# A change to a kernel

A Trainium2 kernel in raw Bass. Each change is traced through the code before it is run; then its result is given, and at the end why.

## The inputs

The reference program's inputs, by name, type and shape:

~~~text
L0_attn_x: float32 [2, 1024, 128]
L0_attn_Wq: float32 [128, 128]
L0_attn_bq: float32 [128]
L0_attn_Wk: float32 [128, 128]
L0_attn_bk: float32 [128]
L0_attn_Wv: float32 [128, 128]
L0_attn_bv: float32 [128]
L0_attn_Wo: float32 [128, 128]
L0_attn_bo: float32 [128]
L0_ffn_router_w: float32 [128, 8]
L0_ffn_router_b: float32 [8]
L0_ffn_expert_up: float32 [8, 512, 128]
L0_ffn_expert_down: float32 [8, 128, 512]
L1_attn_norm_w: float32 [128]
L1_attn_x_proj_w: float32 [136, 128]
L1_attn_dt_proj_w: float32 [128, 8]
L1_attn_dt_proj_b: float32 [128]
L1_attn_A_log: float32 [128, 64]
L1_attn_D: float32 [128]
L1_attn_out_proj_w: float32 [128, 128]
L1_ffn_w_router: float32 [128, 8]
L1_ffn_b_router: float32 [8]
L1_ffn_w1: float32 [8, 128, 256]
L1_ffn_b1: float32 [8, 256]
L1_ffn_w2: float32 [8, 256, 128]
L1_ffn_b2: float32 [8, 128]
~~~

## The kernel

This version passes the check below. Parts that the changes do not touch are left out, as marked.

~~~python
from contextlib import ExitStack
import numpy as np
import concourse.bass as bass
from concourse import mybir
ACT = mybir.ActivationFunctionType
ALU = mybir.AluOpType
AX = mybir.AxisListType
F32 = mybir.dt.float32
F32R = mybir.dt.float32r
BF16 = mybir.dt.bfloat16
I32 = mybir.dt.int32
U32 = mybir.dt.uint32
P = 128
D = 128
B, S = 2, 1024
T = B * S
NT = T // P
TB = 512
NTB = T // TB
# ... lines 20 to 26 left out
HR = 64
HP = P // HR
# ... lines 29 to 33 left out
ST_ = S // P
SCALE = HD ** -0.5
MASKED = -1e30
STATE = 64
RANK = 8
CHUNK = 64
RMS_EPS = 1e-6
NM = S // CHUNK
NSTEP = CHUNK
TU = 4
TC = 8
NC = NSTEP // TC
NUN = NSTEP // TU
W = NM * D
HALF = W // 2
RG = 4
KR = 12
RUNS = ((0, 3), (3, 2), (5, 1))
DG = 10
NDG = -(-D // DG)
DBK = 512 // (NM * TU)
BKU = D // DBK
NPART = 3
YP = 2
TI = 4
NI = NSTEP // TI
# ... lines 60 to 84 left out
def build(nc, t_in, scratch, out):
    with ExitStack() as ctx:
# ... lines 87 to 117 left out
        xpw = sb("xpw", [P, RANK + 2 * STATE])
        xpb = sb("xpb", [P, 3 * STATE])
# ... lines 120 to 124 left out
        alog = sb("alog", [P, STATE])
        apart = sb("apart", [P, NPART, STATE], BF16)
# ... lines 127 to 153 left out
        arena = sb("arena", [P, ARENA])
# ... lines 155 to 157 left out
            assert top[0] <= ARENA, top[0]
            return arena[:, top[0] - n:top[0]]
        def at(a0, n):
            assert a0 + n <= ARENA
            return arena[:, a0:a0 + n]
        wup = at(GW0, E * F0).rearrange("p (e f) -> p e f", e=E)
        wdn = at(GW0 + E * F0, E * F0).rearrange("p (e c d) -> p e c d", e=E, d=D)
        stage_f = at(SIDE0, 4096)
        table = at(SIDE0 + 4096, ST_ * D)
        cos, sin = [table[:, n * ST_ * D // 2:(n + 1) * ST_ * D // 2].rearrange("p (i f) -> p i f", i=ST_) for n in range(2)]
        maskf = at(SIDE0 + 4096 + ST_ * D, 2 * P).rearrange("p (a b) -> p a b", a=2)
        kept = SIDE0
        gxt = [at(a0, NTG * D).rearrange("p (i d) -> p i d", d=D) for a0 in (2 * S, 19072)]
        gyg = [at(a0, TOP * HT * D).rearrange("p (k i d) -> p k i d", k=TOP, d=D) for a0 in (SIDE0, 19072 + NTG * D)]
        ghT = at(SIDE0 + 2048, 2 * F0).rearrange("p (a f) -> p a f", a=2)
# ... lines 173 to 178 stand in the diff
        yt = xt
        yg = at(16128, B * HT * D).rearrange("p (b i d) -> p b i d", b=B, d=D)
        hT = at(18176, 2 * F1).rearrange("p (a c n) -> p a c n", a=2, c=F1 // P)
        hrow = at(SIDE0 + 3328, 2 * F1).rearrange("p (a f) -> p a f", a=2)
        xsT = at(SIDE0 + 3840, 2 * P).rearrange("p (a n) -> p a n", a=2)
        up1s = [at(a0, E * F1).rearrange("p (e f) -> p e f", e=E) for a0 in (24320, 4096)]
        dn1s = [at(a0 + E * F1, E * F1).rearrange("p (e c d) -> p e c d", e=E, c=F1 // P) for a0 in (24320, 4096)]
        top[0] = 0
        kzf = carve(2 * T)
        qzf = carve(2 * T)
        qkf = carve(NT * 2 * D)
        qk = qkf.rearrange("p (i c d) -> p i c d", c=2, d=D)
        probT = qkf.rearrange("p (s h q) -> p s h q", s=2, h=HG)
        vflat = carve(T + P)
# ... lines 193 to 210 left out
        czf = carve(2 * TU * NM * 32)
        cz = czf.rearrange("p (s j n) -> p s j n", s=2, j=4)
        aw = carve(D * P // 2).bitcast(BF16).rearrange("p (d n) -> p d n", n=P)
        dts0 = carve(NDG * NM * TC // 2)
# ... lines 215 to 220 left out
        usf = [stage_b[:, n * TI * 4 * D:(n + 1) * TI * 4 * D] for n in (0, 2)]
        bsf = [stage_b[:, n * TI * 4 * P:(n + 1) * TI * 4 * P] for n in (1, 3)]
        us = [f.rearrange("p (t m d) -> p t m d", m=4, d=D) for f in usf]
        bs = [f.rearrange("p (t m n) -> p t m n", m=4, n=P) for f in bsf]
        dts1 = xn[:].rearrange("p i d -> p (i d)")[:, 0:NDG * NM * TC // 2]
        dts = [f.bitcast(BF16).rearrange("p (g n) -> p g n", g=NDG) for f in (dts0, dts1)]
# ... lines 227 to 231 left out
        uparts, bparts = [decayf[1][:, n * NPART * T // 2:(n + 1) * NPART * T // 2].bitcast(BF16).rearrange(
            "p (a n) -> p a n", a=NPART) for n in range(2)]
        dtparts = arena[:, top[0] - 2 * W:top[0] - 2 * W + NPART * T // 2].bitcast(BF16).rearrange(
            "p (k a b n) -> p k a b n", k=NC, a=NPART, b=B)
# ... lines 236 to 246 left out
        apart_step = sem("apart_step")
        alog_exp = sem("alog_exp")
        aw_in = sem("aw_in")
        stored = sem("stored")
        u_out = sem("u_out")
        dt0_out = sem("dt0_out")
        b_out = sem("b_out")
        dt_out = sem("dt_out")
        u_in = [sem("u_in0"), sem("u_in1")]
        b_in = [sem("b_in0"), sem("b_in1")]
        dt_in = [sem("dt_in0"), sem("dt_in1")]
# ... lines 258 to 341 left out
        AT = {k: sem(f"att_{k}") for k in (
            "qkv_done", "qkv_copied", "qkv_taken", "rotated",
            "causal_ready", "pads_ready", "parts", "unit_split", "v_placed", "q_turned0", "q_turned1", "k_turned0", "k_turned1", "returned",
# ... lines 345 to 347 left out
        SC = {k: sem(f"scan_{k}") for k in (
            "rms_ready", "rms_std", "xr_ready", "xr_turned", "xrT_ready", "xn_turned", "xd_ready",
            "zeroed", "lo_done", "loT_ready", "dt_done", "bc_done", "b_rest", "cT_ready", "z_added", "z_ready",
# ... lines 351 to 395 left out
        after = [gelus[1]]
# ... lines 397 to 431 left out
        def _(sp):
# ... lines 433 to 440 left out
            def clear(b):
                for i0, i1 in ((0, 8), (8, 16), (16, NTG)):
                    sp.dma_start(scratch[f"xs{b}"][i0 * P:i1 * P, :].rearrange("(i p) d -> p i d", p=P),
                                 zeros[:, 0:i1 - i0, :]).then_inc(rows_clear[b], 16)
            sp.dma_start(x[:, HT:NT, :], x_dram[:, HT:NT, :]).then_inc(x_in, 16)
            sp.wait_ge(pool_step, 1)
            clear(0)
            for ex in range(0, E, 2):
                sp.dma_start(wup[:, ex:ex + 2], t_in["up0"][:, ex:ex + 2]).then_inc(weights_in, 16)
                sp.dma_start(wdn[:, ex:ex + 2], t_in["dn0"][:, ex:ex + 2]).then_inc(weights_in, 16)
            def gelu_fetch(m, b):
                sp.wait_ge(grows_moved[b], GMOVE * (2 * m + 1))
                if m == 1 and b == 0:
                    sp.wait_ge(AT["max_done"], NSB * NU)
                    sp.wait_ge(AT["st_done"], 2 * NST * (NU - 1))
                if m == 1 and b == 1:
                    sp.wait_ge(AT["proj_added"], NTB)
# ... lines 458 to 463 stand in the diff
                    sp.dma_start(scratch[f"ys{b}"][i0 * P:i1 * P, :].rearrange("(i p) d -> p i d", p=P), gxt[b][:, i0:i1, :]
# ... lines 465 to 470 stand in the diff
            sp.dma_start(rb[1][:], t_in["rb1"].partition_broadcast(P)).then_inc(later_in, 16)
            for dst, name in ((wqkv, "wqkv"), (wo, "wo"), (cos, "cos"), (sin, "sin"), (maskf, "masks")):
                sp.dma_start(dst[:], t_in[name]).then_inc(later_in, 16)
            for n, name in enumerate(("bq", "bk", "bv")):
                sp.dma_start(bqkv[:, n * D:(n + 1) * D], t_in[name].partition_broadcast(P)).then_inc(later_in, 16)
            sp.dma_start(bo[:], t_in["bo"].partition_broadcast(P)).then_inc(later_in, 16)
            for dst, name in ((xpw, "xpw"), (xpb, "xpb"), (dtw, "dtw"), (dtb, "dtb"), (dskip, "dskip"), (opw, "opw"),
                              (alog, "a_log")):
                sp.dma_start(dst[:], t_in[name]).then_inc(later_in, 16)
            sp.dma_start(nw[:], t_in["norm_w"].partition_broadcast(P)).then_inc(later_in, 16)
            gelu_put(0, 0, GSTORES[0:1])
            gelu_fetch(0, 1)
            gelu_put(0, 0, GSTORES[1:])
            gelu_put(0, 1, GSTORES)
            for v in range(NU):
                sp.wait_ge(AT["unit_split"], 2 * v + 2)
                if v >= 2:
                    sp.wait_ge(AT["s_done"], NSB * (v - 1))
                if v >= 3:
                    sp.wait_ge(AT["st_done"], 2 * NST * (v - 2))
# ... lines 491 to 496 stand in the diff
                sp.dma_start(dst, t_in[name]).then_inc(relu_weights_in, 16)
            gelu_put(1, 0, GSTORES[0:2])
            gelu_fetch(1, 1)
            gelu_put(1, 0, GSTORES[2:])
            gelu_put(1, 1, GSTORES)
            def relu_tiles(st):
                m = st["half"] // B
                def fetch(b):
                    sp.wait_ge(rows_moved[b], MOVE * (2 * m + 1))
                    for g, (i0, i1) in enumerate(LOADS):
                        sp.dma_start(xt[:, b, i0:i1, :], scratch[f"xs{b}"][i0 * P:i1 * P, :].rearrange("(i p) d -> p i d", p=P)
                                     ).then_inc(xt_in[b][g], 16)
                def put(b, stores):
                    for i0, i1 in stores:
                        sp.wait_ge(RT["y_copied"], (st["half"] + b) * NTL + i1)
                        sp.dma_start(scratch[f"ys{b}"][i0 * P:i1 * P, :].rearrange("(i p) d -> p i d", p=P), yt[:, b, i0:i1, :]
                                     ).then_inc(ys_in[b], 16)
                fetch(0)
                if st is relus[0]:
                    put(0, STORES)
                    fetch(1)
                else:
                    put(0, STORES[0:2])
                    fetch(1)
                    put(0, STORES[2:])
# ... lines 522 to 585 stand in the diff
                    sp.wait_ge(SC["in_done"], 3 * TI * (k - 1))
                    fetch_inputs(k)
                    if k % 2 == 0 and k // 2 + 1 < NC:
                        sp.wait_ge(SC["spread_done"], 2 * BKU * (k // 2))
                        fetch_dt(k // 2 + 1)
                sp.wait_ge(SC["in_done"], 3 * NSTEP)
                sp.wait_ge(SC["spread_done"], NUN * BKU)
                for dst, name in ((up1s[1], "up1"), (dn1s[1], "dn1")):
                    sp.dma_start(dst, t_in[name]).then_inc(relu_weights_in, 16)
                sp.wait_ge(SC["yT_ready"], NUN)
                relu_tiles(relus[1])
            for b in range(B):
# ... lines 598 to 604 stand in the diff
        def task_tensor(e, st, what, g):
            if what == "qkv":
                for i in (2 * g, 2 * g + 1):
                    qkv_tile(e, i)
            elif what == "turn":
                n = st["turn"] + g
                e.wait_ge(LN["xn_ready"], st["norm"] + g + 1)
                if not (isinstance(n, int) and n == 0):
                    e.wait_ge(LN["xnT_ready"], n)
                bank = task_bank(st, what, g)
                if bank == 0:
                    e.wait_ge(AT["proj_added"], NTB // B)
                for j in range(TPB):
                    at = xn_flat[:, bass.ds(xn_at(st, g) + j * P, P)]
                    mm = e.transpose(ps[:, bank, j * P:(j + 1) * P], at, ident[:])
# ... lines 620 to 629 left out
            elif what == "gcount":
# ... lines 631 to 634 left out
                to = ps[:, route_bank(st, g), HT * E:(2 * HT + 1) * E]
                e.matmul(to, before_b[:], chosen[:].rearrange("p i e -> p (i e)"), start=True, stop=False)
                for i in range(HT):
                    mm = e.matmul(to[:, (i + 1) * E:], ones_b[:], chosen[:, i:i + 1, :].to_broadcast([P, HT - i, E]),
# ... lines 639 to 651 left out
            elif what == "rcount":
# ... lines 653 to 655 left out
                to = ps[:, 7, HT * E:(2 * HT + 1) * E]
                e.matmul(to, before_b[:], chosen[:].rearrange("p i e -> p (i e)"), start=True, stop=False)
                for i in range(HT):
                    mm = e.matmul(to[:, (i + 1) * E:], ones_b[:], chosen[:, i:i + 1, :].to_broadcast([P, HT - i, E]),
# ... lines 660 to 676 left out
        def gelu_mixture_tensor(e, st, nxt):
# ... lines 678 to 681 left out
            m, of = st["ghalf"] // B, {}
# ... lines 683 to 685 left out
            for s in range(B * NTG + 2):
# ... lines 687 to 704 left out
                if 1 <= s <= B * NTG:
                    n1 = n - 1
                    b1, i1 = divmod(s - 1, NTG)
                    of[s - 1] = e.value_load(gexpert_of[0:1, b1, i1:i1 + 1], min_val=0, max_val=E - 1)
# ... lines 709 to 716 left out
                if s >= 2:
                    n2, ex = n - 2, of[s - 2]
# ... lines 719 to 726 left out
        def relu_mixture_tensor(e, st, nxt):
# ... lines 728 to 734 left out
            m, of = st["half"] // B, {}
# ... lines 736 to 739 left out
            for first, last in runs:
# ... lines 741 to 743 left out
                for s in range(first, last + 3):
# ... lines 745 to 759 left out
                    if first + 1 <= s <= last:
                        n1 = n - 1
                        b1, i1 = divmod(s - 1, NTL)
                        of[s - 1] = e.value_load(expert_of[0:1, b1, i1:i1 + 1], min_val=0, max_val=E - 1)
                        e.wait_ge(RT["xT_ready"], n1 + 1)
                        at_least(e, RT["h_copied"], n1 - 1)
                        e.matmul(ps[:, n1 % 2, 0:F1], xsT[:, n1 % 2, :], up1[:, bass.ds(of[s - 1], 1), :].rearrange("p e f -> p (e f)"),
# ... lines 767 to 774 left out
                    if s >= first + 3:
                        n3, ex = n - 3, of[s - 3]
                        e.wait_ge(RT["relu_done"], n3 + 1)
                        at_least(e, RT["y_copied"], n3)
                        to = ps[:, 4, 0:P]
                        e.matmul(to, ones_b[0:NPART], b2p[0:NPART, bass.ds(ex, 1), :].rearrange("p e d -> p (e d)"), start=True, stop=False)
                        for c in range(nf):
                            mm = e.matmul(to, hT[:, n3 % 2, c, :],
# ... lines 783 to 789 left out
        def unit_tensor(e, items, u, par, first):
            for what, k, n in items:
# ... lines 792 to 808 left out
                elif what == "s":
# ... lines 810 to 819 left out
                    for m, (i, half) in enumerate(group):
                        rows = slice(h % HP * HR, (h % HP + 1) * HR)
                        mm = e.matmul(ps[:, n % 2, m * w:(m + 1) * w], qT[vp][rows, i, h // HP, :],
                                      kT[v % 3][rows, 4 * half:4 * half + w // P, h // HP, :], start=True, stop=True)
                    mm.then_inc(AT["s_done"], 1)
                elif what == "st":
# ... lines 826 to 833 left out
                    for h in range(2):
                        rows = slice(h * HR, (h + 1) * HR)
                        mm = e.matmul(ps[:, 2 + 2 * pair + h, 0:w], kT[v % 3][rows, j, pair, :],
                                      qm[rows, vp, pair, half * 512 + q0:half * 512 + 512], start=True, stop=True)
# ... lines 838 to 903 left out
        def dt_piece(a, g, m2):
            of = (soft if a else zt)[:, g * TB:(g + 1) * TB].rearrange("p (l m k t) -> p m k l t", l=4, m=2, t=TC)
            return of[:, m2, 1:]
        def dt_part(a, g, m2):
            j0 = m2 * 8 + g % 2 * 4
            return dtparts[:, 1:, a, g // 2, j0 * TC:(j0 + 4) * TC].rearrange("p k (l t) -> p k l t", t=TC)
        def dt0_piece(a, b):
            of = (soft if a else zt)[:, b * S:(b + 1) * S].rearrange("p (j m k t) -> p m k j t", j=8, m=2, t=TC)
            return of[:, :, 0]
        def dt0_part(a, b):
            return dtparts[:, 0, a, b, :].rearrange("p (m j t) -> p m j t", m=2, t=TC)
        def unit_of(bank):
            return bank // BKU, bank % BKU
        def spread_bank(e, n):
# ... lines 918 to 924 stand in the diff
                d = q * DBK + j
                nk = KR * min(DG, D - d // DG * DG)
                of = dts[k % 2][0:nk, d // DG, :].rearrange("p (m t) -> p m t", t=TC)
                mm = e.matmul(ps[:, 4 + n % 2, j * 64:(j + 1) * 64], aw[0:nk, d, :],
                              of[:, :, th * TU:(th + 1) * TU], start=True, stop=True)
            mm.then_inc(SC["spread_done"], 1)
# ... lines 931 to 938 stand in the diff
                    mm = e.matmul(ps[:, r, mm_ * D:(mm_ + 1) * D], bs[k % 2][rows, t % TI, mm_, :],
                                  us[k % 2][rows, t % TI, mm_, :], start=True, stop=True)
                    if mm_ == 3 and r >= 1:
                        mm.then_inc(SC["in_done"], 1)
        def state_out(e, t):
            u, t4 = t // TU, t % TU
            if t4 == 0:
                e.wait_ge(SC["c_placed"], 2 * u + 2)
                if u >= 2:
                    e.wait_ge(SC["yT_ready"], u - 1)
            for mh in range(4):
                for ml in range(4):
                    m = 4 * mh + ml
                    mm = e.matmul(ps[32 * ml:32 * ml + 32, 6 + u % 2, 0:D], cz[:, u % 2, ml, (4 * mh + t4) * 32:(4 * mh + t4 + 1) * 32],
# ... lines 953 to 958 left out
        def scan_tensor(e):
# ... lines 960 to 973 left out
            def rows_b(g):
                if g == 0:
                    e.wait_ge(RT["y_copied"], (relus[0]["half"] + B) * NTL)
                if g >= 2:
                    e.wait_ge(SC["b_cast"], NPART * 2)
                for i in range(TPB * g, TPB * (g + 1)):
                    half = STATE * (1 - i // 8)
# ... lines 981 to 983 left out
            def rows_c(g):
# ... lines 985 to 987 left out
                e.matmul(ps[64 * b:64 * b + 64, c_bank(g), :], xpw[:, RANK + STATE:RANK + 2 * STATE],
                         ut[:, g * TB:(g + 1) * TB], start=True, stop=True).then_inc(SC["bc_done"], 1)
            def b_rest(a, g):
                e.wait_ge(SC["b_cast"], B_CASTS.index((a, g)) + 1)
                e.matmul(ps[:, 4 + g % 2, :], minus_b[:], bparts[:, NPART - 1 - a, g * TB:(g + 1) * TB],
                         start=False, stop=True, skip_group_check=True).then_inc(SC["b_rest"], 1)
            def u_rest(a, g):
                e.wait_ge(SC["u_cast"], U_CASTS.index((a, g)) + 1)
                e.matmul(ps[:, g, :], minus_b[:], uparts[:, a, g * TB:(g + 1) * TB],
# ... lines 997 to 1049 left out
            steps_of(3)
            rows_b(2)
            rows_b(3)
            rows_c(2)
            rows_c(3)
            b_rest(0, 2)
            b_rest(0, 3)
            b_rest(1, 2)
            b_rest(1, 3)
            turn_u(2)
            turn_u(3)
            u_rest(0, 2)
            u_rest(0, 3)
            skip(2)
# ... lines 1064 to 1070 stand in the diff
            inputs(e, 0, (0, 1))
            inputs(e, 0, (2, 3))
            ahead = BKU
            for t in range(NSTEP):
                todo = [n for n in range(ahead, ahead + (5 if t < 4 else 4)) if n < NUN * BKU]
                ahead += len(todo)
                for n in todo[0:1]:
                    spread_bank(e, n)
                if t + 1 < NSTEP:
                    e.wait_ge(SC["added"], 3 * t + 1)
                    inputs(e, t + 1, (0, 1))
                for n in todo[1:2]:
                    spread_bank(e, n)
                for n in todo[2:3]:
                    spread_bank(e, n)
# ... lines 1086 to 1116 left out
        def task_scalar(e, st, what, g):
            if what == "rms":
                e.wait_ge(SC["rms_ready"], g + 1)
                half = slice(g * HT, (g + 1) * HT)
# ... lines 1121 to 1236 left out
                e.copy(vall[:, i, :], ps[:, qkv_bank(i), 2 * D:3 * D]).then_inc(AT["qkv_taken"], 1)
        def attention_scalar(e):
            e.sem_inc(AT["exp_done"], 2)
            e.activation(alog[:], alog[:], ACT.Exp).then_inc(alog_exp, 1)
            def go(items, u, par, at, first=False):
                unit_scalar(e, items, u, par, first)
            go.engine = e
            units(go)
            for g in range(EARLY, NTB):
                e.wait_ge(AT["ctxT_turned"], g + 1)
                e.copy(xnT[:, g * TB:(g + 1) * TB], ps[:, g % 2, :]).then_inc(AT["ctxT_ready"], 1)
        def decay_bank(e, n):
            u, q = unit_of(n)
            d0 = q * DBK
# ... lines 1251 to 1258 stand in the diff
            e.wait_ge(SC["spread_done"], n + 1)
            to = decayf[u % 2].rearrange("p (t m d) -> p t m d", t=TU, d=D)[:, :, :, d0:d0 + DBK]
            e.activation(to, ps[:, 4 + n % 2, :].rearrange("p (d m t) -> p t m d", d=DBK, t=TU), ACT.Exp,
                         scale=-1.0).then_inc(SC["decay_ready"], 1)
        def place_c(e, u):
            if u == 0:
                e.wait_ge(SC["cT_ready"], NTB)
            if u >= 2:
                e.wait_ge(SC["y_done"], TU * (u - 1))
            for b in range(B):
                rows = slice(64 * b, 64 * b + 64)
                to = cz[rows, u % 2, :, 16 * b:16 * b + 15 * 33 + 1:33].rearrange("p l (h t) -> p l h t", t=TU)
                of = cT[rows].rearrange("p (h l t) -> p l h t", h=4, l=4)[:, :, :, u * TU:(u + 1) * TU]
                e.copy(to, of).then_inc(SC["c_placed"], 1)
# ... lines 1273 to 1277 left out
        def state_place(e, u):
            e.wait_ge(SC["y_turned"], u + 1)
            to = yT.rearrange("p (b h l m t) -> p b m h l t", b=B, h=2, l=4, m=2)
            of = ps[:, 6 + u % 2, D:2 * D].rearrange("p (l b m h t) -> p b m h l t", l=4, b=B, m=2, h=2)
            for b in range(B):
                for m2 in range(2):
                    ins = e.copy(to[:, b, m2, :, :, u * TU:(u + 1) * TU], of[:, b, m2])
            ins.then_inc(SC["yT_ready"], 1)
        def scan_scalar(e):
# ... lines 1287 to 1308 left out
            def b_cast(a, g):
                e.wait_ge(SC["bc_done"], BCS.index(("b", g)) + 1)
                at_least(e, SC["b_rest"], U_RESTS.index((a - 1, g)) + 1 if a else 0)
                e.copy(bparts[:, NPART - 1 - a, g * TB:(g + 1) * TB], ps[:, 4 + g % 2, :]).then_inc(SC["b_cast"], 1)
            def c_copy(g):
                e.wait_ge(SC["bc_done"], BCS.index(("c", g)) + 1)
                rows, h = slice(64 * (g // 2), 64 * (g // 2) + 64), g % 2
                to = cT[rows].rearrange("p (m h l t) -> p h m l t", m=2, h=2, l=4)
                e.copy(to[:, h], ps[rows, c_bank(g), :].rearrange("p (l m t) -> p m l t", l=4, m=2)).then_inc(SC["cT_ready"], 1)
# ... lines 1318 to 1325 left out
            def u_cast(a, g):
                e.wait_ge(SC["u_turned"], g + 1)
                at_least(e, SC["u_rest"], U_RESTS.index((a - 1, g)) + 1 if a else 0)
                e.copy(uparts[:, a, g * TB:(g + 1) * TB], ps[:, g, :]).then_inc(SC["u_cast"], 1)
# ... lines 1330 to 1380 left out
            e.wait_ge(SC["zeroed"], 1)
# ... lines 1382 to 1423 left out
        def split_heads(e, finish, u, par, at, which):
            full = {c: heads(rot, at + c * T) for c in which}
            if 0 in which:
                e.memset(qpad[:, par, :, :, AT_MAX:AT_MAX + 3], 0.0)
            for a in range(3):
                for c in which:
                    for n in (Q_PARTS, K_PARTS)[c][a]:
                        ins = e.tensor_copy(pads[c][:, par, :, :, n:n + HD], full[c] if a == 0 else rests[c])
                finish(ins)
                if a < 2:
                    for c in which:
                        n = (Q_PARTS, K_PARTS)[c][a][0]
                        ins = e.tensor_tensor(rests[c], full[c] if a == 0 else rests[c],
                                              pads[c][:, par, :, :, n:n + HD], ALU.subtract)
                    finish(ins)
        def rotate(e, then, b):
            half = D // 2
            t1 = qzf[:, 2 * S:2 * S + ST_ * half].rearrange("p (i f) -> p i f", f=half)
            t2 = qzf[:, 3 * S:3 * S + ST_ * half].rearrange("p (i f) -> p i f", f=half)
            tiles = slice(b * ST_, (b + 1) * ST_)
            for c in range(2):
                even, odd = qk[:, tiles, c, 0::2], qk[:, tiles, c, 1::2]
                for part, (ea, oa) in enumerate(((cos, sin), (sin, cos))):
                    e.tensor_tensor(t1, even, ea[:], ALU.mult)
                    then(e.tensor_tensor(t2, odd, oa[:], ALU.mult))
                    then(e.tensor_tensor(rotv[:, c, tiles, part * half:(part + 1) * half], t1, t2, ALU.subtract))
            e.sem_inc(AT["rotated"], 1)
        @block.gpsimd
        def _(e):
# ... lines 1453 to 1458 left out
            def split(u, par, at):
                done = [0]
                def finish(ins):
                    done[0] += 1
                    ins.then_inc(AT["parts"], 1)
                    e.wait_ge(AT["parts"], 5 * (u - 1) + done[0])
# ... lines 1465 to 1492 left out
            def attention_pool(e):
# ... lines 1494 to 1508 left out
                for a in range(NPART):
                    e.tensor_copy(apart[:, NPART - 1 - a, :], alog[:]).then_inc(apart_step, 1)
                    if a < NPART - 1:
                        e.wait_ge(apart_step, 2 * a + 1)
                        e.tensor_tensor(alog[:], alog[:], apart[:, NPART - 1 - a, :], ALU.subtract).then_inc(apart_step, 1)
                        e.wait_ge(apart_step, 2 * a + 2)
                def pool_go(items, u, par, at, first=False):
                    if not first and u < NU:
                        pool_unit(u, par, at)
                pool_go.engine = e
                units(pool_go)
            def scan_pool(e):
                for t in range(1, NSTEP):
                    u, t4 = t // TU, t % TU
                    for n in range(YP):
                        cols = slice(HALF + n * 512, HALF + (n + 1) * 512)
# ... lines 1525 to 1531 stand in the diff
                        e.tensor_tensor(hsf[t % 3][:, cols], decayf[u % 2][:, t4 * W + cols.start:t4 * W + cols.stop],
                                        hsf[(t - 1) % 3][:, cols], ALU.mult).then_inc(SC["pool_multiplied"], 1)
            def clear_pads():
                for words in padf:
                    ins = e.memset(words, 0.0)
                ins.then_inc(AT["pads_ready"], 1)
                e.wait_ge(AT["pads_ready"], 1)
                e.memset(kpad[:, :, :, :, AT_MAX:AT_MAX + 3], 1.0).then_inc(AT["pads_ready"], 1)
                e.memset(causal[:, 0:3 * P], 0.0)
                e.wait_ge(later_in, LATER)
                e.tensor_copy(causal[:, 3 * P:4 * P], maskf[:, 0, :]).then_inc(AT["causal_ready"], 1)
            def bias_parts():
                b2r, bias = b2p[0:NPART].rearrange("p e d -> p (e d)"), b2w.rearrange("p i d -> p (i d)")
                e.wait_ge(bias_in, 16)
                pool_chain(e.tensor_tensor(low_rows[0:NPART], ident[0:NPART, 1:2], ident[0:NPART, 2:3], ALU.add))
                for rows in (low_rows[0:NPART], ident[0:NPART, 2:3]):
                    pool_chain(e.tensor_copy(b2r, bias))
                    pool_chain(e.tensor_tensor(b2r, b2r, rows.to_broadcast([NPART, E * D]), ALU.mult))
# ... lines 1550 to 1552 left out
            def gelu_scatter(m, b):
# ... lines 1554 to 1556 left out
                for k in range(TOP):
                    for i in range(HT):
                        e.indirect_dma_start(scratch[f"xs{b}"], bass.IndirectOffsetOnAxis(ap=gslot_of[:, b, k, i:i + 1], axis=0),
                                             xn[:, b * HT + i, :], None).then_inc(grows_moved[b], 16)
            def gelu_gather(m, b):
                e.wait_ge(gys_in[b], 16 * len(GSTORES) * (m + 1))
                for k in range(TOP):
                    for i in range(HT):
                        e.indirect_dma_start(gyg[b][:, k, i, :], None, scratch[f"ys{b}"],
# ... lines 1566 to 1577 left out
            def relu_scatter(st, b):
                e.wait_ge(RT["slots_ready"], st["half"] + b + 1)
                for i in range(HT):
                    e.indirect_dma_start(scratch[f"xs{b}"], bass.IndirectOffsetOnAxis(ap=slot_of[:, b, i:i + 1], axis=0),
                                         xn[:, b * HT + i, :], None).then_inc(rows_moved[b], 16)
            def relu_gather(m, b):
                e.wait_ge(ys_in[b], 16 * len(STORES) * (m + 1))
                for i in range(HT):
                    e.indirect_dma_start(yg[:, b, i, :], None, scratch[f"ys{b}"],
                                         bass.IndirectOffsetOnAxis(ap=slot_of[:, b, i:i + 1], axis=0)).then_inc(rows_moved[b], 16)
            def relu_mixture_pool(e, st, nxt):
                m = st["half"] // B
                relu_scatter(st, 0)
                if st is relus[0]:
                    gelu_gather(1, 1)
                    relu_gather(0, 0)
                relu_scatter(st, 1)
                if st is relus[0]:
                    for area in (czf, aw):
                        e.memset(area, 0.0).then_inc(SC["zeroed"], 1)
                else:
                    relu_gather(m, 0)
                relu_gather(m, 1)
            e.memset(eps[:], LN_EPS)
            pool_chain(e.memset(zeros, 0.0))
            run_stages(e, attention_pool, scan_pool, gelu_mixture_pool, relu_mixture_pool)
        @block.vector
        def _(e):
            def link(ins):
                chained[0] += 1
                ins.then_inc(chain, 1)
                e.wait_ge(chain, chained[0])
            def task_vector(st, what, g):
                if what in ("rms", "xr"):
                    return scale_vector(what, g)
                if what in ("rpick", "rslots", "rweights", "add"):
                    return route_vector(st, what, g)
# ... lines 1615 to 1639 left out
                elif what == "norm":
# ... lines 1641 to 1648 left out
                    to = (xn_flat, xn_at(st, g))
# ... lines 1650 to 1654 left out
                    for j in range(TPB):
                        ins = e.tensor_scalar(to[0][:, bass.ds(to[1] + j * P, P)], xf[:, bass.ds(g * TB + j * P, P)],
                                              mv[:, j, 0:1], rstd[:, j:j + 1], ALU.subtract, ALU.mult)
                    ins.then_inc(LN["xn_ready"], 1)
            def scale_vector(what, g):
                if what == "rms":
                    half = slice(g * HT, (g + 1) * HT)
# ... lines 1662 to 1829 left out
            def unit_vector(items, u, par, at, first):
                for what, k, n in items:
                    v, vp = u + k, (par + k) % 2
                    if what == "s":
# ... lines 1834 to 1837 left out
                        for m, (i, half) in enumerate(group):
                            at_max = i * HG * 2 + h * 2 + half
                            to, of = maxf[:, at_max:at_max + 1], ps[:, n % 2, m * w:(m + 1) * w]
                            if i // 4 == half:
                                ins = e.tensor_tensor_reduce(masked_s[n % 2][:, m * w:(m + 1) * w], of, causal[:, 4 * P - w:4 * P], 1.0, MASKED,
                                                             ALU.add, ALU.max, to)
                            else:
                                ins = e.tensor_reduce(to, of, AX.X, ALU.max)
# ... lines 1846 to 1866 left out
                    elif what == "oturn":
# ... lines 1868 to 1873 left out
                        b, c0 = at(k) // (ST_ * D), at(k) % (ST_ * D)
                        e.tensor_tensor(
                            ctxv[:, b * ST_ + 4 * n:b * ST_ + 4 * n + 4, c0:c0 + HG * HD].rearrange("p i (h c) -> p i h c", h=HG),
# ... lines 1877 to 1891 left out
            def add_input(t, n):
                banks, cols = ((slice(0, 2), slice(0, HALF)), (2, slice(HALF, HALF + 512)), (3, slice(HALF + 512, W)))[n]
                e.wait_ge(SC["in_done"], 3 * t + n + 1)
                of = ps[:, banks, :].rearrange("p a b -> p (a b)") if n == 0 else ps[:, banks, :]
                to = hsf[t % 3][:, cols]
                if t == 0:
                    e.tensor_copy(to, of).then_inc(SC["added"], 1)
                    return
                if n == 0:
                    e.wait_ge(SC["multiplied"], t)
                else:
                    e.wait_ge(SC["pool_multiplied"], YP * (t - 1) + n)
                e.tensor_tensor(to, to, of, ALU.add).then_inc(SC["added"], 1)
            def decay_state(t):
                u, t4 = t // TU, t % TU
# ... lines 1907 to 1913 stand in the diff
                e.tensor_tensor(hsf[t % 3][:, 0:HALF], decayf[u % 2][:, t4 * W:t4 * W + HALF], hsf[(t - 1) % 3][:, 0:HALF],
                                ALU.mult).then_inc(SC["multiplied"], 1)
            def scan_vector(e):
                st = stage_of["scan"]
                parts = [slice(g * TB, (g + 1) * TB) for g in range(NTB)]
                def z_add(g):
                    e.wait_ge(SC["dt_done"], g + 1)
                    e.tensor_scalar(zt[:, parts[g]], ps[:, g, :], dtb[:, 0:1], None, ALU.add).then_inc(SC["z_added"], 1)
                def dt_first(b):
                    e.wait_ge(SC["dt_ready"], 2 * b + 2)
                    for a in range(NPART):
                        ins = e.tensor_copy(dt0_part(a, b), dt0_piece(a, b))
                        if a < NPART - 1:
                            link(ins)
                            link(e.tensor_tensor(dt0_piece(1, b), dt0_piece(a, b), dt0_part(a, b), ALU.subtract))
                    ins.then_inc(SC["dt0_cast"], 1)
                def b_cast(a, g):
                    e.wait_ge(SC["bc_done"], BCS.index(("b", g)) + 1)
                    at_least(e, SC["b_rest"], U_RESTS.index((a - 1, g)) + 1 if a else 0)
                    e.tensor_copy(bparts[:, NPART - 1 - a, parts[g]], ps[:, 4 + g % 2, :]).then_inc(SC["b_cast"], 1)
                def dt_rest(n, g):
                    e.wait_ge(SC["dt_cast"], DT_CASTS.index((n, g)) + 1)
                    for m2 in range(2):
                        ins = e.tensor_tensor(dt_piece(1, g, m2), dt_piece(n, g, m2), dt_part(n, g, m2), ALU.subtract)
                    ins.then_inc(SC["dt_rest"], 1)
                def dt_sum(g):
                    e.wait_ge(SC["ln_ready"], g + 1)
                    e.wait_ge(SC["z_added"], g + 1)
                    e.scalar_tensor_tensor(out=zt[:, parts[g]], in0=zt[:, parts[g]], scalar=0.0, in1=soft[:, parts[g]],
                                           op0=ALU.max, op1=ALU.add).then_inc(SC["dt_ready"], 1)
                def u_product(g):
                    e.wait_ge(SC["bc_done"], BCS.index(("c", 1 if g < 2 else 3)) + 1)
                    e.wait_ge(SC["dt_ready"], g + 1)
                    e.tensor_tensor(ut[:, parts[g]], zt[:, parts[g]], ut[:, parts[g]], ALU.mult).then_inc(SC["u_ready"], 1)
                def skip_add(g):
                    e.wait_ge(SC["skip_done"], g + 1)
                    e.tensor_tensor(xf[:, parts[g]], xf[:, parts[g]], ps[:, 6 + g % 2, :], ALU.add).then_inc(SC["prep_done"], 1)
# ... lines 1951 to 2021 left out
def kernel(**inputs):
# ... lines 2023 to 2026 left out
    arrays = {
# ... lines 2028 to 2034 left out
        "b1": a("L1_ffn_b1").reshape(E, F1 // P, P).transpose(2, 0, 1),
        "b2": a("L1_ffn_b2").reshape(-1),
        "xpw": a("L1_attn_x_proj_w").T,
        "xpb": np.pad(a("L1_attn_x_proj_w")[RANK:RANK + STATE].T, ((0, 0), (STATE, STATE))),
        "dtw": a("L1_attn_dt_proj_w").T,
        "dtb": a("L1_attn_dt_proj_b").reshape(D, 1), "dskip": a("L1_attn_D").reshape(D, 1),
        "opw": a("L1_attn_out_proj_w").T, "norm_w": a("L1_attn_norm_w"),
        "a_log": a("L1_attn_A_log"),
        "wqkv": np.concatenate([a("L0_attn_Wq"), a("L0_attn_Wk"), a("L0_attn_Wv")], axis=1),
        "bq": a("L0_attn_bq"), "bk": a("L0_attn_bk"), "bv": a("L0_attn_bv"),
        "wo": a("L0_attn_Wo"), "bo": a("L0_attn_bo"),
        **constants(),
    }
    arrays = {f"{k}_dram": np.ascontiguousarray(v) for k, v in arrays.items()}
    nc = bacc.Bacc("TRN2", target_bir_lowering=False, num_devices=1)
# ... lines 2050 to 2057 stand in the diff
    build(nc, t_in, scratch, out)
    r = run(nc, [arrays], core_ids=[0])
    return r.results[0]["out_dram"].reshape(B, S, D)
~~~

## The check

Each version is built for the chip and then run in the instruction-level simulator with its race detector on. The run must end, and the outputs must be finite and agree with the reference within bounds. A version can fail by a data race, a semaphore race, a deadlock, NaN or inf, wrong values, a read of memory that it has not written, or a refusal by the build. The simulator fills memory that was never written with NaN and refuses most reads of bytes that still belong to an earlier tile.

## Change 1, to the kernel above

~~~diff
--- before.py
+++ after.py
@@ -173,6 +173,7 @@
         gwup = at(5120, 2 * F0).rearrange("p (a f) -> p a f", a=2)
         gxT = at(SIDE0 + 3072, 2 * P).rearrange("p (a n) -> p a n", a=2)
         zeros = at(8192, HT * D).rearrange("p (i d) -> p i d", d=D)
+        zeros_b = at(8192, KR * STATE).bitcast(BF16)
         b2w = at(9216, E * D)[0:NPART].rearrange("p (e d) -> p e d", d=D)
         before_f = at(10240, P)
         xt = at(3 * T * 2, B * NTL * D).rearrange("p (b i d) -> p b i d", b=B, d=D)
@@ -458,6 +459,18 @@
                 for g, (i0, i1) in enumerate(GLOADS):
                     sp.dma_start(gxt[b][:, i0:i1, :], scratch[f"xs{b}"][i0 * P:i1 * P, :].rearrange("(i p) d -> p i d", p=P)
                                  ).then_inc(xt_in[b][g], 16)
+            def place_weights():
+                sp.wait_ge(apart_step, 5)
+                sp.wait_ge(stored, 16)
+                for c0, na in RUNS:
+                    for b in range(B):
+                        r0 = 2 * c0 + b
+                        sp.dma_start(scratch["ap"][r0:r0 + 2 * na - 1:2, :, b * STATE:(b + 1) * STATE].rearrange("a d n -> d a n"),
+                                     apart[:, NPART - na:NPART, :]).then_inc(stored, 16)
+            def load_weights():
+                sp.wait_ge(stored, 16 * (1 + B * len(RUNS)))
+                for dg in range(DG):
+                    sp.dma_start(aw[KR * dg:KR * (dg + 1), dg::DG, :], scratch["ap"][:, dg::DG, :]).then_inc(aw_in, 16)
             def gelu_put(m, b, stores):
                 for i0, i1 in stores:
                     sp.wait_ge(GT["y_copied"], (B * m + b) * NTG + i1)
@@ -465,6 +478,8 @@
                                  ).then_inc(gys_in[b], 16)
             gelu_fetch(0, 0)
             clear(1)
+            sp.dma_start(scratch["ap"].rearrange("r d n -> (r d) n").rearrange("(p q) n -> p (q n)", p=P), zeros_b
+                         ).then_inc(stored, 16)
             sp.dma_start(b2w.rearrange("p i d -> p (i d)"), t_in["b2"].partition_broadcast(NPART)).then_inc(bias_in, 16)
             for dst, name in ((rw[1], "rw1"), (b1c, "b1")):
                 sp.dma_start(dst[:], t_in[name]).then_inc(later_in, 16)
@@ -491,6 +506,7 @@
                 for to, pad, turned in ((qT[v % 2], qpad, f"q_turned{v % 2}"), (kT[v % 3], kpad, f"k_turned{v % 2}")):
                     sp.dma_start_transpose(to.rearrange("p i a t -> p (i a) t"),
                                            pad[:, v % 2].rearrange("p i h c -> p (i h c)")).then_inc(AT[turned], 16)
+            place_weights()
             gelu_fetch(1, 0)
             sp.wait_ge(AT["proj_added"], NTB)
             for dst, name in ((up1s[0], "up1"), (dn1s[0], "dn1")):
@@ -522,64 +538,53 @@
                 put(1, STORES)
             relu_tiles(relus[0])
             if "scan" in stage_of:
-                sp.wait_ge(apart_step, 5)
-                sp.dma_start(scratch["ap"].rearrange("a d n -> d a n"), apart[:]).then_inc(stored, 16)
-                sp.wait_ge(stored, 16)
                 sp.wait_ge(SC["zeroed"], 2)
-                for c0, na in RUNS:
-                    for dg in range(DG):
-                        for b in range(B):
-                            r0 = KR * dg + 2 * c0 + b
-                            sp.dma_start(aw[r0:r0 + 2 * na - 1:2, dg::DG, b * STATE:(b + 1) * STATE],
-                                         scratch["ap"][NPART - na:NPART, dg::DG, :]).then_inc(aw_in, 16)
+                load_weights()
+                def fetch_rows(to, name, k, landed):
+                    for r in range(RG):
+                        of = scratch[name][r // 2, TI * k:TI * (k + 1), :, :, r % 2, :]
+                        sp.dma_start(to[k % 2][32 * r:32 * r + KR].rearrange("p (t n) -> p t n", t=TI),
+                                     of.rearrange("t a b n -> (a b) t n")).then_inc(landed[k % 2], 16)
                 def fetch_inputs(k):
-                    for r in range(RG):
-                        m2, hh = r // 2, r % 2
+                    fetch_rows(usf, "u", k, u_in)
+                    fetch_rows(bsf, "b", k, b_in)
+                def fetch_dt(k):
+                    full = D // DG
+                    sp.dma_start(dts[k % 2][0:DG * KR, 0:full, :],
+                                 scratch["dt"][k, 0:full * DG].rearrange("(g d) r n -> (d r) g n", d=DG)).then_inc(dt_in[k % 2], 16)
+                    sp.dma_start(dts[k % 2][0:(D - full * DG) * KR, full, :],
+                                 scratch["dt"][k, full * DG:D].rearrange("d r n -> (d r) n")).then_inc(dt_in[k % 2], 16)
+                def store_rows(name, parts, t0, t1, landed):
+                    for m2 in range(2):
                         for c0, na in RUNS:
-                            rows = slice(32 * r + 2 * c0, 32 * r + 2 * c0 + 2 * na)
-                            for to, name, a0, landed in ((usf, "u", 0, u_in), (bsf, "b", NPART - na, b_in)):
-                                of = scratch[name][m2, TI * k:TI * (k + 1), a0:a0 + na, :, hh, :]
-                                sp.dma_start(to[k % 2][rows].rearrange("p (t n) -> p t n", t=TI),
-                                             of.rearrange("t a b n -> (a b) t n")).then_inc(landed[k % 2], 16)
-                def fetch_dt(k):
-                    for dg in range(DG):
-                        ng = len(range(dg, D, DG))
-                        for c0, na in RUNS:
-                            r0 = KR * dg + 2 * c0
-                            sp.dma_start(dts[k % 2][r0:r0 + 2 * na, 0:ng, :],
-                                         scratch["dt"][dg::DG, k, 0:2 * na, :].rearrange("g r n -> r g n")
-                                         ).then_inc(dt_in[k % 2], 16)
+                            a0 = 0 if name == "u" else NPART - na
+                            sp.dma_start(scratch[name][m2, t0:t1, c0:c0 + na].rearrange("t a b h n -> t a (b h n)"),
+                                         parts[m2 * CHUNK + t0:m2 * CHUNK + t1, a0:a0 + na]).then_inc(landed, 16)
+                nr = len(RUNS)
                 sp.wait_ge(SC["b_cast"], NPART * NTB)
-                for m2 in range(2):
-                    sp.dma_start(scratch["b"][m2, 0:TI].rearrange("t a b h n -> t a (b h n)"),
-                                 bparts[m2 * CHUNK:m2 * CHUNK + TI]).then_inc(stored, 16)
+                store_rows("b", bparts, 0, TI, stored)
                 sp.wait_ge(SC["dt0_cast"], B)
                 for c0, na in RUNS:
-                    sp.dma_start(scratch["dt0"][:, 2 * c0:2 * c0 + 2 * na, :],
+                    sp.dma_start(scratch["dt"][0, :, 2 * c0:2 * c0 + 2 * na, :],
                                  dtparts[:, 0, 0:na].rearrange("p a b n -> p (a b) n")).then_inc(dt0_out, 16)
-                sp.wait_ge(dt0_out, 16 * len(RUNS))
-                full = D // DG
-                sp.dma_start(dts[0][0:DG * KR, 0:full, :],
-                             scratch["dt0"][0:full * DG].rearrange("(g d) r n -> (d r) g n", d=DG)).then_inc(dt_in[0], 16)
-                sp.dma_start(dts[0][0:(D - full * DG) * KR, full, :],
-                             scratch["dt0"][full * DG:D].rearrange("d r n -> (d r) n")).then_inc(dt_in[0], 16)
+                sp.wait_ge(stored, 16 * (1 + 4 * nr))
+                fetch_rows(bsf, "b", 0, b_in)
+                sp.wait_ge(dt0_out, 16 * nr)
+                fetch_dt(0)
                 sp.wait_ge(SC["u_cast"], NPART * NTB)
-                for m2 in range(2):
-                    sp.dma_start(scratch["u"][m2, 0:TI].rearrange("t a b h n -> t a (b h n)"),
-                                 uparts[m2 * CHUNK:m2 * CHUNK + TI]).then_inc(stored, 16)
-                sp.wait_ge(stored, 16 * 5)
-                fetch_inputs(0)
+                store_rows("u", uparts, 0, TI, stored)
+                sp.wait_ge(stored, 16 * (1 + 6 * nr))
+                fetch_rows(usf, "u", 0, u_in)
                 sp.wait_ge(SC["dt_cast"], NPART * NTB)
-                sp.dma_start(scratch["dt"].rearrange("d k r n -> d (k r n)"),
-                             dtparts.rearrange("p k a b n -> p (k a b n)")).then_inc(dt_out, 16)
-                for name, parts, landed in (("u", uparts, u_out), ("b", bparts, b_out)):
-                    for m2 in range(2):
-                        sp.dma_start(scratch[name][m2, TI:CHUNK].rearrange("t a b h n -> t a (b h n)"),
-                                     parts[m2 * CHUNK + TI:(m2 + 1) * CHUNK]).then_inc(landed, 16)
-                sp.wait_ge(u_out, 16 * 2)
-                sp.wait_ge(b_out, 16 * 2)
+                for c0, na in RUNS:
+                    sp.dma_start(scratch["dt"][1:, :, 2 * c0:2 * c0 + 2 * na, :].rearrange("k d r n -> d k (r n)"),
+                                 dtparts[:, 1:, 0:na].rearrange("p k a b n -> p k (a b n)")).then_inc(dt_out, 16)
+                store_rows("u", uparts, TI, CHUNK, u_out)
+                store_rows("b", bparts, TI, CHUNK, b_out)
+                sp.wait_ge(u_out, 16 * 2 * nr)
+                sp.wait_ge(b_out, 16 * 2 * nr)
                 fetch_inputs(1)
-                sp.wait_ge(dt_out, 16)
+                sp.wait_ge(dt_out, 16 * nr)
                 sp.wait_ge(SC["xn_turned"], NTB)
                 fetch_dt(1)
                 for k in range(2, NI):
@@ -598,7 +603,7 @@
                 sp.wait_ge(RT["added"], (relus[-1]["half"] + b + 1) * HT)
                 sp.dma_start(out.rearrange("(i p) d -> p i d", p=P)[:, b * HT:(b + 1) * HT, :], x[:, b * HT:(b + 1) * HT, :]
                              ).then_inc(stored, 16)
-            sp.wait_ge(stored, 16 * (5 + B))
+            sp.wait_ge(stored, 16 * (1 + 6 * len(RUNS) + B))
         xn_flat = xn[:].rearrange("p i d -> p (i d)")
         def xn_at(st, g):
             return g * TB if st["kind"] in ("scan", 0, 1) else 0
@@ -918,7 +923,7 @@
             u, q = unit_of(n)
             k, th = u * TU // TC, u % (TC // TU)
             if q == 0 and th == 0:
-                e.wait_ge(dt_in[k % 2], 16 * 2 if k == 0 else 16 * (2 - 2 * (k % 2) + DG * len(RUNS) * ((k + 1) // 2)))
+                e.wait_ge(dt_in[k % 2], 16 * 2 * (k // 2 + 1))
             if n >= 2:
                 e.wait_ge(SC["decay_ready"], n - 1)
             for j in range(DBK):
@@ -931,8 +936,8 @@
         def inputs(e, t, banks):
             k = t // TI
             if t % TI == 0 and 0 in banks:
-                e.wait_ge(u_in[k % 2], 16 * RG * len(RUNS) * (k // 2 + 1))
-                e.wait_ge(b_in[k % 2], 16 * RG * len(RUNS) * (k // 2 + 1))
+                e.wait_ge(u_in[k % 2], 16 * RG * (k // 2 + 1))
+                e.wait_ge(b_in[k % 2], 16 * RG * (k // 2 + 1))
             for mm_ in range(4):
                 for r in banks:
                     rows = slice(32 * r, 32 * r + KR)
@@ -1064,7 +1069,7 @@
             u_rest(1, 2)
             u_rest(1, 3)
             skip(3)
-            e.wait_ge(aw_in, 16 * DG * len(RUNS) * B)
+            e.wait_ge(aw_in, 16 * DG)
             for n in range(BKU):
                 spread_bank(e, n)
             e.wait_ge(SC["prep_done"], NTB)
@@ -1251,8 +1256,8 @@
             if q == 0 and u == 0:
                 e.wait_ge(SC["skip_done"], NTB)
             if q == 0 and u == 1:
-                e.wait_ge(b_out, 16 * 2)
-                e.wait_ge(u_out, 16 * 2)
+                e.wait_ge(b_out, 16 * 2 * len(RUNS))
+                e.wait_ge(u_out, 16 * 2 * len(RUNS))
             if q == 0 and u >= 2:
                 e.wait_ge(SC["multiplied"], TU * (u - 1) - 1)
                 e.wait_ge(SC["pool_multiplied"], YP * (TU * (u - 1) - 1))
@@ -1525,7 +1530,7 @@
                         if t4 == 0 and n == 0 or t == 1 and n == 0:
                             e.wait_ge(SC["decay_ready"], BKU * (u + 1))
                         if t == 1 and n == 0:
-                            e.wait_ge(dt_out, 16)
+                            e.wait_ge(dt_out, 16 * len(RUNS))
                         if t >= 3 and n == 0:
                             e.wait_ge(SC["y_done"], t - 2)
                         e.wait_ge(SC["added"], 3 * (t - 1) + 2 + n)
@@ -1907,7 +1912,7 @@
                 if t4 == 0 or t == 1:
                     e.wait_ge(SC["decay_ready"], BKU * (u + 1))
                 if t == 1:
-                    e.wait_ge(dt_out, 16)
+                    e.wait_ge(dt_out, 16 * len(RUNS))
                 if t >= 3:
                     e.wait_ge(SC["y_done"], t - 2)
                 e.wait_ge(SC["added"], 3 * (t - 1) + 1)
@@ -2050,8 +2055,8 @@
     t_in = {k[:-5]: nc.dram_tensor(k, v.shape, mybir.dt.from_np(v.dtype), kind="ExternalInput").ap()
             for k, v in arrays.items()}
     out = nc.dram_tensor("out_dram", (T, D), F32, kind="ExternalOutput").ap()
-    shapes = {"dt": (D, NC, NPART * B, NM * TC), "u": (2, CHUNK, NPART, B, 2, 4 * D), "b": (2, CHUNK, NPART, B, 2, 4 * P), "dt0": (D, KR, NM * TC),
-              "ap": (NPART, D, STATE)}
+    shapes = {"dt": (NC, D, KR, NM * TC), "u": (2, CHUNK, KR // B, B, 2, 4 * D), "b": (2, CHUNK, KR // B, B, 2, 4 * P),
+              "ap": (KR, D, B * STATE)}
     scratch = {k: nc.dram_tensor(f"{k}_parts", v, BF16, kind="Internal").ap() for k, v in shapes.items()}
     scratch.update({f"{k}{b}": nc.dram_tensor(f"{k}{b}_rows", (NTG * P, D), F32, kind="Internal").ap()
                     for k in ("xs", "ys") for b in range(B)})
~~~

### Trace

1. Hunks in order.
- `zeros_b`: a BF16 view of arena words 8192 to 8960.
- `place_weights`, `load_weights`: `apart` to `scratch["ap"]` to `aw`; semaphores `apart_step`, `stored`, `aw_in`.
- After `clear(1)`: a DMA zeroes `scratch["ap"]` from `zeros_b` and adds 16 to `stored`.
- After the attention units: `place_weights()`.
- Scan block: `fetch_rows`, `fetch_dt`, `store_rows`, new counts on `stored`, `dt_out`, `u_out`, `b_out`; the `b` fetch for k=0 moves earlier.
- Final wait on `stored`.
- Tensor waits on `dt_in`, `u_in`, `b_in`, `aw_in`.
- Scalar waits on `b_out`, `u_out`; pool and vector waits on `dt_out`.
- DRAM shapes: `dt`, `u`, `b`, `ap` changed, `dt0` removed.

2. Shape of the zero store. `KR * STATE` is 12*64 = 768 fp32 words, or 1536 BF16 elements. `ap` is (12, 128, 128) = 196608 elements; with p=128, q = 12 and each row has 12*128 = 1536. Equal. The memset of `zeros` covers HT*D = 8*128 = 1024 words, so all 768 are zero. SP executed `sp.wait_ge(pool_step, 1)` earlier, and `pool_chain(e.memset(zeros, 0.0))` is the producer. Contents are good, and the `b2w` load starts at 9216, past 8960.

3. Weight placement. For (c0, na, b) = (0,3,0), the rows are 0:5:2, so 0, 2, 4; for (3,2,1), r0=7 and the slice 7:10:2 gives 7, 9; for (5,1,1), r0=11 and 11:12:2 gives 11. All 12 rows receive one 64-column half; the other half stays zero. Source `apart[:, NPART-na:NPART, :]` is [128, na, 64], matching the rearranged destination. `apart_step` reaches 3 copies + 2 subtractions = 5. The zero store and the placements write the same DRAM bytes, and `sp.wait_ge(stored, 16)` separates them.

4. Weight load. Destination `aw[12*dg:12*dg+12, dg::10, :]` is [12, ng, 128], and source `ap[:, dg::10, :]` is the same. For dg=0, ng=13; for dg=9, the rows are 108 to 120 and ng=12. Row 12*dg+2*c0+b+2*a gets part NPART-na+a, exactly the old mapping. Other columns of those rows stay zero from the memset, ordered by `sp.wait_ge(SC["zeroed"], 2)`. Ten DMAs match `16 * DG`. The load waits for 16*(1+2*3) = 112, which is one zero store plus six placements, the total issued so far.

5. Remaining counts of `stored`. The `b` stores are 2*3 = 6, total 13 = 1+4*3. The `u` stores add 6, total 19 = 1+6*3. The end adds B=2, total 21. Each wait asks for every increment issued up to then, so no partial completions can meet it.

6. Layout of `u` and `b`. KR//B = 6 slots; the runs fill 0..2, 3..4 and 5. The source row is T = 2048 BF16, and b*h*n = 2*2*512 = 2048. On fetch, a has stride 2048 and b has stride 1024, so `(a b)` merges into 12 rows; the destination is [12, 4, 512]. The parts taken are 0:na for `u` and NPART-na:NPART for `b`, as before. `u_in` and `b_in` gain 4 DMAs per k: k=0 and 1 ask 64, k=8 asks 320, k=15 asks 512. A later fetch waits for `in_done`, 3*TI*(k-1), so its buffer is consumed.

7. Layout of `dt`. `dtparts` holds 8*3*2*128 = 6144 BF16, equal to NPART*T. The first chunk is stored by three DMAs and awaited with `dt0_out` at 48; chunks 1 to 7 by three more, awaited with `dt_out` at 48. For fetching, full=12: 120 rows by 12 groups, then 8*12 = 96 rows in group 12. `nk` for d=127 is 12*8 = 96, so the unfilled rows 96..119 of that group are not read. Two DMAs per k give 32*(k//2+1): k=0 32, k=2 64, k=7 128. Pool and vector both wait for 48 at t=1. These agree, including the scalar wait of 96 on each of `b_out` and `u_out` (2*3 stores).

8. Does moving the `b` fetch for k=0 overwrite something live? Previously both inputs were fetched after `SC["u_cast"]` reached NPART*NTB. Now `fetch_rows(bsf, "b", 0, b_in)` writes `stage_b` after all `b_cast`, `dt0_cast` and the `stored` wait. What `stage_b` aliases stands in lines left out, so this stays open and carries little weight.

9. Could the early SP waits lock? `apart_step` needs `alog_exp`, and `alog` arrives by `later_in`, issued by SP long before the units. The zero store has no wait of its own. `place_weights` therefore proceeds once pool has split the weights, and no printed cycle appears.

10. Who next writes arena words 8192 to 8960, and after which event? After `top[0] = 0`, `kzf` takes 0..4096, `qzf` 4096..8192, and `qkf = carve(NT * 2 * D)` takes 8192..12288. The attention stage fills `qk` with q and k before `rotate` reads it. The rotated data feed the units, whose `unit_split` SP awaits before reaching `place_weights()`. So that overwrite precedes SP's first wait on `stored`.

11. Does another path order the zero store's read before it? For the old reads of `zeros`, `clear(b)` increments `rows_clear[b]`, a semaphore separate from `stored`. The zero store increments only `stored`, and its first printed wait is `sp.wait_ge(stored, 16)` in `place_weights`, after the units. A left-out wait on `stored` ahead of attention would have locked the passing version: its first `stored` increment came in the scan block. No semaphore edge therefore leads from this store to the `qk` writer.

12. Might queue position supply the edge? Later loads such as `bias_in` and `later_in` are issued behind it on SP. The Trainium skill's DMA page says HWDGE completion is not FIFO per issuing engine, as a DMA may use only some of 16 engines. It does guarantee that an earlier descriptor in the same engine's queue has finished reading when a later one completes, so a later 16-engine load could protect the read on the chip. That is not a semaphore edge for this store; whether the detector credits it is unseen. The passing code awaits `b_out` and `u_out` separately, though both store groups are issued from SP one after the other.

13. Weighing. Shapes, row maps and counts close. The riskiest new access is the read of `zeros_b`: its completion is unawaited until after the attention stage has reused words 8192..8960 as `qkf`. The elapsed time is long, so values would likely be right, but nothing printed orders the two accesses. The earlier `bsf` fetch is a second, weaker exposure. The forecast is a data race on the arena, with doubt over how the detector treats DMAs of one queue.

Verdict before the run: it fails with a data race (chance of passing: 42 in 100).

### Result

The version passed the check. It also gave the right result on a Trainium2 chip.

## Why change 1 passed

A near version produced NaN or inf:

~~~text
NonfiniteError: arena has 13 nan elements, 0.08463541666666667%
~~~

From that version to this one:

~~~diff
--- before.py
+++ after.py
@@ -532,5 +532,4 @@
                     put(0, STORES)
                     fetch(1)
-                    load_weights()
                 else:
                     put(0, STORES[0:2])
@@ -540,4 +539,6 @@
             relu_tiles(relus[0])
             if "scan" in stage_of:
+                sp.wait_ge(SC["zeroed"], 2)
+                load_weights()
                 def fetch_rows(to, name, k, landed):
                     for r in range(RG):
@@ -1598,5 +1599,6 @@
                 relu_scatter(st, 1)
                 if st is relus[0]:
-                    e.memset(czf, 0.0).then_inc(SC["zeroed"], 1)
+                    for area in (czf, aw):
+                        e.memset(area, 0.0).then_inc(SC["zeroed"], 1)
                 else:
                     relu_gather(m, 0)
~~~

The weakest point is what `load_weights` leaves unwritten in `aw`. For one `d`, `aw[KR * dg:KR * (dg + 1), dg::DG, :]` fills 12 rows of 128 elements, 1536 in all. `spread_bank` reads `aw[0:nk, d, :]`, with `nk` = 12*10 = 120 for a full group, which is 15360 elements. The other 108 rows must be zero so that each `d` uses only its own dt rows. `for area in (czf, aw):` clears them, and `sp.wait_ge(SC["zeroed"], 2)` keeps the load behind that clear.

The near version cleared only `czf` and loaded during the ReLU stage. Its message fits this: 13 elements at 0.08463541666666667% is 13 of 15360, the size of one such operand. The likely NaNs are old fp32 arena data read as BF16 in the unloaded rows. The rule comes from the code: a matmul contracts over every row that it names.

The new `zeros_b` read also held in the run. The DMA page says that a later descriptor's completion on the same engine's queue implies that an earlier one has finished reading. The 128-partition store and the 128-partition loads behind it would share all 16 engines. That this is what the race detector credits is likely, not shown.

The trace in hindsight. Steps 11 to 13 went wrong. Step 11 said "No semaphore edge therefore leads from this store to the `qk` writer". Step 12 then cited the rule that supplies one for a read: the completion of a later descriptor on that queue, which `later_in` signals for the loads issued behind the store. It set this aside as "not a semaphore edge for this store". The printed order, the store first and then `sp.dma_start(dst[:], t_in[name]).then_inc(later_in, 16)` for `wqkv`, with a split over 16 engines, spoke for safety before the run. The absence of a direct wait on `stored` was taken for a race.

Step 4 named the `aw` memset and its wait correctly, yet never set 12 loaded rows against the 120 that `spread_bank` reads, and step 13 did not rank this as the risk. Step 8 left the early `bsf` fetch open, and step 13 called it "a second, weaker exposure"; the passing version has that fetch, and the run reported no fault there. The counts 112, 208 (13*16), 304 (19*16), 96 and 48 recount correctly.

To carry over. When a block-structured operand is loaded by fewer or earlier DMAs, compare the rows loaded per index with the rows the matmul reads, and find the clear and wait that cover the rest. For a DMA that only reads SBUF, count a later awaited DMA on the same engines' queue as proof that the read is over.
